# A change to a kernel

A Trainium2 kernel in Tile. Each change is traced through the code before it is run; then its result is given, and at the end why.

## The inputs

The reference program's inputs, by name, type and shape:

~~~text
x: float32 [3125, 256]
src: int32 [103125]
dst: int32 [103125]
edge_attr_16: float32 [103125, 16]
edge_attr_4: float32 [103125, 4]
L0_gnn_Wp: float32 [256, 256]
L0_gnn_a_src: float32 [1, 8, 32]
L0_gnn_a_trg: float32 [1, 8, 32]
L0_gnn_Wskip: float32 [256, 256]
L0_gnn_bias: float32 [256]
L0_mix_Wqkv: float32 [256, 768]
L0_mix_Wproj: float32 [256, 256]
L0_mix_bproj: float32 [256]
L0_mix_ln_g: float32 [256]
L0_mix_ln_b: float32 [256]
L0_mix_Wg1: float32 [256, 64]
L0_mix_bg1: float32 [64]
L0_mix_Wg2: float32 [64, 256]
L0_mix_bg2: float32 [256]
L0_ffn_gamma: float32 [256]
L0_ffn_beta: float32 [256]
L0_ffn_Wr: float32 [256, 8]
L0_ffn_br: float32 [8]
L0_ffn_W1: float32 [8, 256, 512]
L0_ffn_b1: float32 [8, 512]
L0_ffn_W2: float32 [8, 512, 256]
L0_ffn_b2: float32 [8, 256]
L1_gnn_W1: float32 [4, 64, 256]
L1_gnn_a1: float32 [4, 128]
L1_gnn_W2: float32 [256, 256]
L1_gnn_a2: float32 [512]
L1_mix_Wq: float32 [256, 256]
L1_mix_Wk: float32 [256, 256]
L1_mix_Wv: float32 [256, 256]
L1_mix_Wm: float32 [256, 256]
L1_mix_W1: float32 [512, 512]
L1_mix_W2: float32 [512, 256]
L1_mix_g1: float32 [256]
L1_mix_b1: float32 [256]
L1_mix_g2: float32 [256]
L1_mix_b2: float32 [256]
L1_ffn_sW1: float32 [256, 256]
L1_ffn_sb1: float32 [256]
L1_ffn_sW2: float32 [256, 128]
L1_ffn_sb2: float32 [128]
L1_ffn_sW3: float32 [128, 256]
L1_ffn_sb3: float32 [256]
L1_ffn_eW1: float32 [4, 256, 128]
L1_ffn_eb1: float32 [4, 128]
L1_ffn_eW2: float32 [4, 128, 64]
L1_ffn_eb2: float32 [4, 64]
L1_ffn_eW3: float32 [4, 64, 256]
L1_ffn_eb3: float32 [4, 256]
L1_ffn_gW: float32 [256, 4]
L1_ffn_gb: float32 [4]
L2_gnn_W: float32 [256, 256]
L2_gnn_att_src: float32 [4, 64]
L2_gnn_att_dst: float32 [4, 64]
L2_gnn_bias: float32 [256]
L2_gnn_gamma: float32 [256]
L2_gnn_beta: float32 [256]
L2_mix_Wq: float32 [256, 256]
L2_mix_Wkv: float32 [512, 256]
L2_mix_Wproj: float32 [256, 256]
L2_mix_bproj: float32 [256]
L2_ffn_Wr: float32 [256, 8]
L2_ffn_br: float32 [8]
L2_ffn_W1: float32 [8, 256, 256]
L2_ffn_b1: float32 [8, 256]
L2_ffn_g1: float32 [8, 256]
L2_ffn_be1: float32 [8, 256]
L2_ffn_m1: float32 [8, 256]
L2_ffn_v1: float32 [8, 256]
L2_ffn_W2: float32 [8, 256, 256]
L2_ffn_b2: float32 [8, 256]
L2_ffn_g2: float32 [8, 256]
L2_ffn_be2: float32 [8, 256]
L2_ffn_m2: float32 [8, 256]
L2_ffn_v2: float32 [8, 256]
L2_ffn_Wo: float32 [8, 256, 256]
L2_ffn_bo: float32 [8, 256]
L3_gnn_W_n: float32 [256, 256]
L3_gnn_attn_l: float32 [8, 32, 4]
L3_gnn_attn_r: float32 [8, 32, 4]
L3_gnn_attn_m: float32 [8, 16, 4]
L3_mix_kln_weight: float32 [8, 1, 32]
L3_mix_kln_bias: float32 [8, 1, 32]
L3_mix_vln_weight: float32 [8, 1, 32]
L3_mix_vln_bias: float32 [8, 1, 32]
L3_ffn_W1: float32 [256, 1024]
L3_ffn_b1: float32 [1024]
L3_ffn_Wg: float32 [1024, 8]
L3_ffn_bg: float32 [8]
L3_ffn_Wd: float32 [8, 1024, 256]
L3_ffn_bd: float32 [8, 256]
~~~

## The kernel

This version passes the check below. Parts that the changes do not touch are left out, as marked.

~~~python
from contextlib import ExitStack
from itertools import chain
import numpy as np
import concourse.bacc as bacc
import concourse.bass as bass
import concourse.tile as tile
from concourse import mybir
from concourse.bass_utils import run_bass_kernel_spmd
F32 = mybir.dt.float32
BF16 = mybir.dt.bfloat16
I32 = mybir.dt.int32
I16 = mybir.dt.int16
U8 = mybir.dt.uint8
AF = mybir.ActivationFunctionType
OP = mybir.AluOpType
AX = mybir.AxisListType
PSUM = bass.MemoryType.PSUM
DRAM = bass.MemoryType.DRAM
P = 128
N = 3125
TP = 125
NT = N // TP
C = 256
KC = C // P
# ... lines 25 to 32 left out
NS = -(-N // P)
# ... lines 34 to 50 left out
GROUPS = [(0, 4), (4, 4), (8, 4), (12, 4), (16, 3), (19, 3), (22, 3)]
def dview(ap, offset, dims):
    return bass.AP(tensor=ap.tensor, offset=ap.offset + offset, ap=[list(d) for d in dims])
class Net:
# ... lines 55 to 59 left out
        self.dram = ctx.enter_context(tc.tile_pool(name="dram", bufs=1, space=DRAM))
        self.norms = ctx.enter_context(tc.tile_pool(name="norms", bufs=7))
# ... lines 62 to 64 left out
        self.ident = c.tile([P, P], F32, name="ident")
        nc.vector.tensor_scalar(self.ident, d, 0.0, None, op0=OP.is_equal)
# ... lines 67 to 76 left out
        self.eps5 = c.tile([P, 1], F32, name="eps5")
# ... lines 78 to 195 left out
        self.has = c.tile([TP, NT], F32, name="has")
# ... lines 197 to 253 left out
    def transposed(self, psum, out, src, scale=None, shift=None, groups=GROUPS):
        nc = self.nc
        for i, (t0, nt) in enumerate(groups):
            for k in range(KC):
                p = psum.tile([P, 4, TP], F32, name="p_tr")
                for t in range(nt):
                    nc.tensor.transpose(p[:, t, :], src[:, t0 + t, k * P:(k + 1) * P], self.ident[:TP, :TP])
                o = out[:, k, t0 * TP:(t0 + nt) * TP]
                q = p[:, :nt, :].rearrange("p t n -> p (t n)")
                if scale is not None:
                    nc.vector.tensor_scalar(o, q, scale[:, k:k + 1], shift[:, k:k + 1], op0=OP.mult, op1=OP.add)
                elif (i + k) % 2:
                    nc.vector.tensor_copy(o, q)
                else:
                    nc.scalar.activation(o, q, AF.Copy)
    def weight(self, pool, name, rows=C):
# ... lines 270 to 275 left out
    def gnn_loads(self, pool, name, EC, wt=None):
        nc = self.nc
        w = pool.tile([P, KC, C + 2 * EC], F32, name="gw_" + name)
        nc.sync.dma_start(w[:, :, :C], self.ins[name + "_w"].rearrange("(k p) f -> p k f", p=P))
        wt = pool.tile([P, KC, C], F32, name="gwt_" + name) if wt is None else wt
        nc.scalar.dma_start(wt, self.ins[name + "_wt"].rearrange("(k p) f -> p k f", p=P))
        a = pool.tile([P, KC, 2 * EC], F32, name="ga_" + name)
        nc.sync.dma_start(a, self.ins[name + "_a"].rearrange("(k p) f -> p k f", p=P))
        return w, wt, a
    def gnn_products(self, loaded, psum, EC, tag):
        nc = self.nc
        w, wt, a = loaded
        for m in range(KC):
            p = psum.tile([P, 512], F32, name=tag)[:, :2 * EC]
            for k in range(KC):
                nc.tensor.matmul(p, wt[:, k, m * P:(m + 1) * P], a[:, k, :], start=(k == 0), stop=(k == KC - 1))
            nc.vector.tensor_copy(w[:, m, C:], p)
        return w
# ... lines 294 to 326 left out
        with tc.tile_pool(name="zero", bufs=1) as c:
# ... lines 328 to 336 left out
    def gnn_edges(self, name, H, EC, slope, masked=False):
# ... lines 338 to 436 left out
    def gnn_gather(self, att, sums, carry, H, eps=None, loop_slope=None):
# ... lines 438 to 520 left out
    def vec(self, pool, name, rows=C):
# ... lines 522 to 539 left out
    def experts(self, pool, name, E, rows, queues=None):
# ... lines 541 to 549 left out
    def moments(self, src, group):
        nc = self.nc
        t0, nt = group
        mv = self.norms.tile([TP, 4, 2], F32, name="mv")
        for t in range(nt):
            st = self.norms.tile([TP, nc.vector.BN_STATS_DIM], F32, name="bn_st")
            nc.vector.bn_stats(st, src[:, t0 + t, :])
            nc.vector.bn_aggr(mv[:, t, :], st)
        return mv
    def normed(self, out, src, group, mv):
        nc = self.nc
        t0, nt = group
        rstd = self.norms.tile([TP, 4], F32, name="rstd")
# ... lines 563 to 570 left out
        t0, nt = group
        mv = w.tile([TP, 4, 2], F32, name="mv")
# ... lines 573 to 576 left out
        rstd = w.tile([TP, 4], F32, name="rstd")
# ... lines 578 to 584 left out
        _, n, E = v.shape
# ... lines 586 to 590 left out
        one = pool.tile([TP, n, E], F32, name="one_" + tag)
# ... lines 592 to 599 left out
        _, n, E = v.shape
# ... lines 601 to 607 left out
        w1 = pool.tile([TP, n], F32, name="w1")
        nc.vector.tensor_scalar(w1, w2, 1.0, None, op0=OP.add)
# ... lines 610 to 619 left out
        _, n, E = v.shape
# ... lines 621 to 628 left out
        _, n, E = p.shape
# ... lines 630 to 646 left out
        _, n, E = wf.shape
# ... lines 648 to 655 left out
    def mm(self, p, pairs):
        for i, (a, b) in enumerate(pairs):
            self.nc.tensor.matmul(p, a, b, start=(i == 0), stop=(i == len(pairs) - 1))
# ... lines 659 to 680 left out
            gate = c.tile([P, KC, N], F32, name="gate")
# ... lines 682 to 698 left out
            inv = c.tile([P, KC], F32, name="inv")
# ... lines 700 to 751 left out
        bias = c.tile([P, C], F32, name="bias_row")
# ... lines 753 to 757 left out
        wskip, bias = weights
        for t in range(t0, t0 + nt):
            p = ps.tile([P, 4, P], F32, name="p_o").rearrange("p a b -> p (a b)")[:TP, :C]
# ... lines 761 to 768 left out
        w1 = self.experts(c, "L0_ffn_W1", E, C)
# ... lines 770 to 804 left out
    def keys_values(self, c, w, x, xn, xT, wkv, work, add=lambda i: None):
        nc, tc = self.nc, self.tc
        kv = c.tile([P, KC, P + 4], F32, name="kv")
        with tc.tile_pool(name="la1", bufs=1, space=PSUM) as ps1, tc.tile_pool(name="la4", bufs=3, space=PSUM) as ps, \
                tc.tile_pool(name="lat", bufs=2, space=PSUM) as pst:
# ... lines 810 to 842 left out
        qs = []
# ... lines 844 to 851 left out
        rows = w.tile([TP, 4, C], F32, name="msg_row", bufs=1)
# ... lines 853 to 872 left out
        wkv = c.tile([P, KC, 2 * C], F32, name="wkv")
# ... lines 874 to 876 left out
    def mix1(self, x, xn, xT, work=iter(()), results=None, wkv=None):
# ... lines 878 to 928 left out
            def ask(i):
                asked[i] = self.queries(w, ps, xT, wq, *GROUPS[i])
# ... lines 931 to 975 left out
    def elu(self, w, att, t0=0, nt=NT):
# ... lines 977 to 980 left out
    def elu_parts(self, w, att):
        nc = self.nc
        es = {}
        def scaled(t, p, inv):
# ... lines 985 to 994 left out
        def finish(t):
            nc.vector.scalar_tensor_tensor(att[:, t, :], es.pop(t), 1.0, att[:, t, :], op0=OP.min, op1=OP.add)
        return scaled, finish
    def elu_turned(self, minus, xT, att, t0, nt, ps):
        nc = self.nc
        half = nt // 2
        for a, na in ((t0, half), (t0 + half, nt - half)):
            for k in range(KC):
                p = ps.tile([P, 512], F32, name="p_o")
                for t in range(na):
                    nc.tensor.transpose(p[:, t * TP:(t + 1) * TP], att[:, a + t, k * P:(k + 1) * P], self.ident[:TP, :TP])
                nc.scalar.activation(xT[:, k, a * TP:(a + na) * TP], p[:, :na * TP], AF.Identity, bias=minus, scale=1.0)
                yield
    def ffn1_weights(self, c):
        nc = self.nc
        E = 4
        s1, s2, s3 = (self.weight(c, f"L1_ffn_sW{i}", rows=r) for i, r in ((1, 256), (2, 256), (3, 128)))
        sb1, sb2 = self.vec(c, "L1_ffn_sb1"), self.vec(c, "L1_ffn_sb2", rows=P)
        e1 = self.experts(c, "L1_ffn_eW1", E, C)
        e2 = self.experts(c, "L1_ffn_eW2", E, P)
        eb1 = self.vecs(c, "L1_ffn_eb1", E, P)
        e3 = c.tile([P, E // 2, C], F32, name="e3")
        nc.scalar.dma_start(e3, self.ins["L1_ffn_eW3"].rearrange("(j i) p f -> (i p) j f", i=2))
        eb2 = c.tile([P, E // 2], F32, name="eb2")
        with nc.allow_non_contiguous_dma("256 words"):
            nc.scalar.dma_start(eb2, dview(self.ins["L1_ffn_eb2"], 0, [[1, P], [P, E // 2]]))
        b3 = c.tile([E + 1, C], F32, name="b3")
        nc.sync.dma_start(b3[:E], self.ins["L1_ffn_eb3"])
        nc.sync.dma_start(b3[E:], dview(self.ins["L1_ffn_sb3"], 0, [[0, 1], [1, C]]))
        own = c.tile([E + 1, E // 2, 2, 64], F32, name="own")
        nc.gpsimd.iota(own, pattern=[[2, E // 2], [1, 2], [0, 64]], base=0, channel_multiplier=-1, allow_small_or_imprecise_dtypes=True)
        nc.vector.tensor_scalar(own, own, 0.0, None, op0=OP.is_equal)
# ... lines 1027 to 1033 stand in the diff
            c = s.enter_context(tc.tile_pool(name="f1", bufs=1))
            w = s.enter_context(tc.tile_pool(name="f1w", bufs=2))
            wr = s.enter_context(tc.tile_pool(name="f1r", bufs=3))
            ps = s.enter_context(tc.tile_pool(name="f1p", bufs=2, space=PSUM))
            s1, s2, s3, sb1, sb2, e1, e2, e3, eb1, eb2, b3, own, gw, gb = weights
            wfs, h1s, h2s, turns, hs, pairs = ({} for _ in range(6))
            def span(i):
# ... lines 1041 to 1047 stand in the diff
                wfs[i] = wr.tile([TP, nt, E + 1], F32, name="wf_1")
                nc.vector.memset(wfs[i][:, :, E:], 1.0)
                nc.vector.tensor_copy(wfs[i][:, :, :E], wf)
            def turn(i):
                n, _ = span(i)
                p = ps.tile([P, 512], F32, name="p_tr")[:E + 1]
                for t in range(GROUPS[i][1]):
                    nc.tensor.transpose(p[:, t * TP:(t + 1) * TP], wfs[i][:, t, :], self.ident[:TP, :TP])
                turns[i] = wr.tile([E + 1, 512], F32, name="wf_t")
                nc.scalar.activation(turns[i][:, :n], p[:, :n], AF.Copy)
            def shared1(i):
                n, cs = span(i)
                h1s[i] = w.tile([P, KC, 512], F32, name="h1")
                for m in range(KC):
                    p = ps.tile([P, 512], F32, name="p_tr")
                    self.mm(p[:, :n], [(s1[:, k, m * P:(m + 1) * P], xT[:, k, cs]) for k in range(KC)])
                    nc.scalar.activation(h1s[i][:, m, :n], p[:, :n], AF.Relu, bias=sb1[:, m:m + 1], scale=1.0)
            def shared2(i):
                n, _ = span(i)
                h1 = h1s.pop(i)
# ... lines 1068 to 1070 left out
                nc.scalar.activation(h2s[i][:, :n], p[:, :n], AF.Relu, bias=sb2[:, 0:1], scale=1.0)
            def first(i, j):
                n, cs = span(i)
                for e in (2 * j, 2 * j + 1):
                    p = ps.tile([P, 512], F32, name="p_tr")
                    self.mm(p[:, :n], [(e1[:, e, k, :], xT[:, k, cs]) for k in range(KC)])
                    hs[i, e] = w.tile([P, 512], F32, name="h1e")
                    nc.scalar.activation(hs[i, e][:, :n], p[:, :n], AF.Relu, bias=eb1[:, e, :], scale=1.0)
            def second(i, j):
                n, _ = span(i)
# ... lines 1081 to 1083 left out
                for u in range(2):
                    nc.tensor.matmul(p[64 * u:64 * u + 64, :n], e2[:, 2 * j + u, 0, :], hs.pop((i, 2 * j + u))[:, :n], start=True, stop=True)
                pair = pairs[i, j] = w.tile([P, 512], F32, name=f"pair{j}")
                nc.scalar.activation(pair[:, :n], p[:, :n], AF.Relu, bias=eb2[:, j:j + 1], scale=1.0)
                nc.vector.tensor_mul(pair[:, :n], pair[:, :n], g[:, :n])
            def third(i, a, b):
                t0, nt = GROUPS[i]
                for t in range(a, min(b, nt)):
                    ts = slice(t * TP, (t + 1) * TP)
                    q = ps.tile([TP, C], F32, name="p_y")
# ... lines 1094 to 1100 stand in the diff
            with tc.manual_schedule(engines={mybir.EngineType.PE}):
                columns(0)
                gate(0)
                for i in range(len(GROUPS) + 1):
# ... lines 1105 to 1109 left out
    def gnn2_out(self, x, xn, att, weights, t0=0, nt=NT):
        nc = self.nc
        for b in range(t0, t0 + nt, 2):
            n = min(2, t0 + nt - b)
            bias, gamma, beta = (r[:, None, :].to_broadcast([TP, n, C]) for r in weights)
# ... lines 1115 to 1118 left out
            mv = self.moments(a, (0, n))
            yield
            self.normed(a, a, (0, n), mv)
# ... lines 1122 to 1136 left out
    def gnn2_blocks(self, x, xn, att, weights, t0, nt):
        nc = self.nc
        for b in range(t0, t0 + nt, 3 if nt == 6 else 4):
# ... lines 1140 to 1145 left out
            mv = self.moments(a, (0, n))
            yield
            rstd = self.norms.tile([TP, 4], F32, name="rstd")
# ... lines 1149 to 1159 left out
    def mix2(self, x, xn, xT, work=iter(()), last=None):
        nc, tc = self.nc, self.tc
        with ExitStack() as s:
            c = s.enter_context(tc.tile_pool(name="m2", bufs=1))
            w = s.enter_context(tc.tile_pool(name="m2w", bufs=2))
            wq, wkv, wproj = (self.weight(c, "L2_mix_" + n) for n in ("Wq", "Wkv", "Wproj"))
# ... lines 1166 to 1199 left out
        nc.scalar.activation(var, var, AF.Sqrt, bias=eps, scale=1.0)
# ... lines 1201 to 1214 left out
        w1, w2, wo = ws
# ... lines 1216 to 1220 left out
        t0, nt = GROUPS[0]
        self.layernorm(xn, x, GROUPS[0])
        for k in range(KC):
            p = ps.tile([P, 4, TP], F32, name="p_o")
# ... lines 1225 to 1227 left out
    def ffn2(self, x, xn, xT, weights, tail=None, between=None):
        nc, tc = self.nc, self.tc
        E = 8
        with ExitStack() as s:
            w = s.enter_context(tc.tile_pool(name="f2w", bufs=2, reuse_waits="tile"))
            ws = s.enter_context(tc.tile_pool(name="f2r", bufs=3, reuse_waits="tile"))
# ... lines 1234 to 1251 left out
            def first(i, e):
                t0, nt = GROUPS[i]
                mid[i, e] = layer(i, e, 0, [xT[:, k, t0 * TP:(t0 + nt) * TP] for k in range(KC)])
# ... lines 1255 to 1315 left out
        H, D = 8, 32
# ... lines 1317 to 1320 left out
        whole = p_kv.rearrange("p m f -> p (m f)")
        nc.tensor.matmul(whole, zero[:, :P], zero, start=True, stop=False)
        for t0, nt in GROUPS:
# ... lines 1324 to 1369 left out
        for t0 in range(0, NT, 2):
# ... lines 1371 to 1383 left out
        w1 = self.weight(c, "L3_ffn_W1")
# ... lines 1385 to 1422 left out
        with self.tc.tile_pool(name="xt_p", bufs=4, space=PSUM) as ps:
            self.transposed(ps, xT, xn)
    def attend(self, name, xT, H, EC, slope, masked=False):
        self.gnn_nodes(name, xT, H, EC)
        return self.gnn_edges(name, H, EC, slope, masked)
class Dense(Net):
# ... lines 1429 to 1538 left out
    def begin(self, pool, x, xn, xT):
        nc, tc = self.nc, self.tc
        self.ctx_d = self.dram.tile([P, KC * (P + 1)], F32, name="ctx_d")
        with ExitStack() as s:
            c = s.enter_context(tc.tile_pool(name="c0", bufs=1))
            w = s.enter_context(tc.tile_pool(name="c0w", bufs=2))
            pst = s.enter_context(tc.tile_pool(name="c0t", bufs=2, space=PSUM))
# ... lines 1546 to 1567 left out
        wkv = c.tile([P, KC, 2 * C], F32, name=name)
# ... lines 1569 to 1589 left out
        with self.tc.tile_pool(name="foldp", bufs=1, space=PSUM) as ps1:
# ... lines 1591 to 1602 left out
        inv = c.tile([P, KC], F32, name="inv")
# ... lines 1604 to 1618 left out
    def columns(self, t):
        return max(0, t * TP * 33 // P - MARGIN), min(NE, -(-(t + 1) * TP * 33 // P) + MARGIN)
    def counts(self, pieces, later):
# ... lines 1622 to 1624 left out
        B = 10
        with ExitStack() as s:
# ... lines 1627 to 1629 left out
            wf = s.enter_context(tc.tile_pool(name="cntf", bufs=1))
# ... lines 1631 to 1731 left out
                gate = w.tile([P, KC, 512], F32, name="gate")
# ... lines 1733 to 1749 left out
    def nodes(self, c, name, H):
        HW = C + H
        return (c.tile([P, NS, HW + 31], F32, name="zs"), c.tile([P, NS, H], F32, name="bar"),
                self.dram.tile([H, N], F32, name="q_" + name))
    def logs(self, c, name, H):
        return c.tile([P, 2, NS, H], F32, name="log_s"), self.dram.tile([H, N], F32, name="log_" + name)
    def node_pieces(self, nodes, name, xT, H, slope, w, ps, logs=None, bias=None, gw=None):
        nc = self.nc
        zs, bar, q_d = nodes
        D = C // H
        HW = H * (D + 1)
        if gw is None:
            gw = self.gnn_weight(w, ps, name, H, "p_a")
# ... lines 1763 to 1768 left out
        for t0, nt in GROUPS:
# ... lines 1770 to 1776 left out
                e = w.tile([P, KC, 512], F32, name="gate")[:H, 0, :nt * TP]
# ... lines 1778 to 1780 left out
            while at < NS and min((at + 1) * P, N) <= (t0 + nt) * TP:
# ... lines 1782 to 1784 left out
                self.mm(p[:n], [(xT[:, k, t * P:t * P + n], gw[:, k, :C + H]) for k in range(KC)])
                zh = zs[:n, t, :HW].rearrange("p (h d) -> p h d", h=H)
                ph = p[:n, :C].rearrange("p (h d) -> p h d", h=H)
                if bias is None:
                    nc.scalar.activation(zh[:, :, :D], ph, AF.Copy)
# ... lines 1790 to 1792 left out
                yield t0 + nt + (4 if at < NS and min((at + 1) * P, N) > (t0 + nt) * TP else 0)
        nc.scalar.activation(bar, es, AF.Exp, scale=slope - 1.0)
        if logs:
            nc.gpsimd.tensor_copy(logs[0][:, 0], es)
            nc.gpsimd.tensor_scalar(logs[0][:, 1], es, slope - 1.0, None, op0=OP.mult)
        nc.scalar.activation(es, es, AF.Exp)
        nc.vector.tensor_scalar(es, es, 2.0 ** -30, None, op0=OP.mult)
        yield
        for h in range(H):
            zh = zs[:, :, h * (D + 1):(h + 1) * (D + 1)]
            nc.vector.tensor_mul(zh[:, :, :D], zh[:, :, :D], es[:, :, h:h + 1].to_broadcast([P, NS, D]))
# ... lines 1804 to 1815 stand in the diff
            work = self.node_pieces(nodes, name, xT, H, slope, w, ps, bias=bias, gw=gw)
            mix(work)
            for _ in work:
                pass
        return nodes
    def weigh(self, w, q, bar, a, n, K, width=875):
        pt = w.tile([P, width], F32, name="pt")
        self.nc.vector.scalar_tensor_tensor(pt[:K, :n], q, bar, a[:K, :n], op0=OP.max, op1=OP.mult)
        return pt
    def count_tile(self, w, t, d0, n, loops, width=875):
        nc = self.nc
        K = min(P, N - t * P)
        a = w.tile([P, width], U8, name="a")
        nc.sync.dma_start(a[:K, :n], self.count_d[t, :K, d0:d0 + n])
        if loops:
            lo, hi = max(t * P, d0), min(t * P + K, d0 + n)
            if lo < hi:
                nc.vector.tensor_add(a[:K, lo - d0:hi - d0], a[:K, lo - d0:hi - d0], self.ident[:K, lo - t * P:hi - t * P])
        return a, K
    def dense_pairs(self, att, nodes, then):
        nc, tc = self.nc, self.tc
        H, D = 8, 32
        W = D + 1
        zs, bar, q_d, log_s, log_d = nodes
        ENGINES = {mybir.EngineType.PE, mybir.EngineType.DVE, mybir.EngineType.Activation, mybir.EngineType.Pool, mybir.EngineType.SP}
        with ExitStack() as s:
            def room(name, bufs, **kw):
                return s.enter_context(tc.tile_pool(name=name, bufs=bufs, reuse_waits="tile", **kw))
            wq, wa, wp, wo, we = room("daq", 2), room("daa", 5), room("dap", 5), room("dao", 2), room("dae", 2)
            in_loop = s.enter_context(ExitStack())
            ps_q, ps_n, ps_f, ps_t = (in_loop.enter_context(tc.tile_pool(name=n, bufs=bufs, space=PSUM, reuse_waits="tile"))
                                      for n, bufs in (("dapq", 1), ("dapn", 2), ("dapf", 3), ("dapt", 1)))
            turns, ends = [], []
            M = 4
# ... lines 1850 to 1858 left out
            def turned(o, k, wait, write):
                for _ in range(wait):
                    yield
                p = ps_t.tile([P, 4, P], F32, name="p_o")[:TP]
# ... lines 1863 to 1866 left out
                inv = wo.tile([TP, 4, 2], F32, name="inv")[:, :k]
# ... lines 1868 to 1877 left out
            def near_rows(u):
                c, h = near[u]
                qs[u] = wq.tile([P, nq], F32, name="q_head")
# ... lines 1881 to 1888 left out
                pt = pts[n] = wp.tile([P, 2, M * TP], F32, name="pt")
# ... lines 1890 to 1933 left out
            def far_sums(m):
                u, t = divmod(m, NS)
                K = min(P, N - t * P)
# ... lines 1937 to 1952 left out
            qs, counts, pts, here, accs, logs, fars, far_pts, far_accs = ({} for _ in range(9))
            with tc.manual_schedule(engines=ENGINES):
# ... lines 1955 to 1963 left out
                for n in range(NN + 1):
# ... lines 1965 to 1971 left out
                    if m <= NF and n >= 4 * m:
                        if m < NF:
# ... lines 1974 to 1976 left out
                            v, k = divmod(m, NS)
                            if k == NS - 1 and v + 1 < H // 2:
# ... lines 1979 to 1986 left out
                while turns or ends:
                    piece()
                in_loop.close()
                last = s.enter_context(tc.tile_pool(name="dapl", bufs=8, space=PSUM, reuse_waits="tile"))
# ... lines 1991 to 2006 stand in the diff
                for t in range(nt + bool(finish)):
                    if t < nt:
                        b, at = divmod(t, half)
                        p = ps.tile([P, 512], F32, name="p_o")[:TP, :3 * P].rearrange("p (i f) -> p i f", i=3)
                        for i, o in enumerate(os):
                            nc.tensor.transpose(p[:, i, :], o[:, b, at * TP:(at + 1) * TP], self.ident)
                    if t and finish:
                        finish(t0 + t - 1)
                    yield
                    if t < nt:
                        inv = wo.tile([TP, 4], F32, name="inv", bufs=2)
                        nc.vector.tensor_scalar(inv, p[:, 2, :].rearrange("p (i j) -> p i j", j=32)[:, :, 0], 1e-30, None, op0=OP.max)
                        nc.vector.reciprocal(inv, inv)
                        scaled(t0 + t, p, inv)
# ... lines 2021 to 2023 left out
            def ask(c, i0):
                t0, nt = chunks[c]
                d0, n = t0 * TP, nt * TP
                for i in range(i0, i0 + 2):
# ... lines 2028 to 2034 stand in the diff
                for c, (t0, nt) in enumerate(chunks):
                    d0, n = t0 * TP, nt * TP
                    half = (nt + 1) // 2
                    banks = [(0, half * TP), (half * TP, n)]
                    qs = queries.pop(t0)
                    acc = [ps1.tile([P, 2, 512], F32, name=f"acc{i}") for i in range(3)]
                    for t in range(NS):
                        a, K = self.count_tile(wa, t, d0, n, loops)
                        pts = [self.weigh(wp, qs[i][:K, :n], bar[:K, t, i:i + 1], a, n, K) for i in range(4)]
                        st = dict(start=(t == 0), stop=(t == NS - 1))
                        for i0 in (0, 2):
                            for b, (b0, b1) in enumerate(banks):
                                for i in range(i0, i0 + 2):
                                    for f in (0, 32):
                                        r = 64 * (i % 2) + f
                                        nc.tensor.matmul(acc[i // 2][r:r + 32, b, :b1 - b0], zs[:K, t, i * W + f:i * W + f + 32],
                                                         pts[i][:K, b0:b1], **st)
                        for b, (b0, b1) in enumerate(banks):
                            for i in range(4):
                                z = i * W + D
                                nc.tensor.matmul(acc[2][32 * i:32 * i + 32, b, :b1 - b0],
# ... lines 2056 to 2061 stand in the diff
                    if t0 + nt < NT:
                        ask(c + 1, 2)
                    os = []
                    for i, p in enumerate(acc):
                        o = wo.tile([P, 2, 512], F32, name=f"o{i}")
                        for b, (b0, b1) in enumerate(banks):
                            nc.scalar.activation(o[:, b, :b1 - b0], p[:, b, :b1 - b0], AF.Copy)
                        os.append(o)
# ... lines 2070 to 2075 stand in the diff
                    pass
                work = then(t0, nt, ps)
                if early:
# ... lines 2079 to 2110 stand in the diff
        src = c.tile([P, NE], I32, name="src_i")
        nc.sync.dma_start(src, ins["src_t"])
        dst = c.tile([P, NE], F32, name="dst_f")
        attn_m = c.tile([P, EC], F32, name="attn_m")
        for q in range(4):
            nc.sync.dma_start(attn_m[32 * q:32 * q + 16, :], ins["L3_gnn_attn_m"])
        gw = c.tile([P, KC, C + 2 * EC], F32, name="gw3")
        with ExitStack() as s:
# ... lines 2119 to 2123 left out
            nc.gpsimd.tensor_copy(gw, self.gnn_weight(w, ps, "g3", EC))
            dst_d = self.dram.tile([1, NE2 * P], I16, name="dst_row16")
# ... lines 2126 to 2130 left out
        return src, dst, attn_m, gw, c.tile([TP, NT, EC], F32, name="er"), dst_d
    def edge_attention(self, x, xT, weights, pieces, then):
        nc, tc, ins = self.nc, self.tc, self.ins
        H, D, EC = 8, 32, 32
        HW = H * (D + 1)
        W = HW + EC
        src, dst, attn_m, gw, er, dst_d = weights
        table = self.dram.tile([N, W], F32, name="tab3")
        with ExitStack() as s:
            with ExitStack() as s2:
                wz = s2.enter_context(tc.tile_pool(name="eaz", bufs=1))
# ... lines 2142 to 2152 left out
            wz = s.enter_context(tc.tile_pool(name="eg", bufs=3))
            w = s.enter_context(tc.tile_pool(name="ew", bufs=2))
            wt = s.enter_context(tc.tile_pool(name="et", bufs=1))
            ps = s.enter_context(tc.tile_pool(name="ep", bufs=1, space=PSUM))
            pst = s.enter_context(tc.tile_pool(name="ept", bufs=2, space=PSUM))
            ps3 = s.enter_context(tc.tile_pool(name="ep3", bufs=2, space=PSUM))
            near = ps.tile([P, 256], F32, name="near")
            iota, node = near[:, :TP], near[:TP, 128:128 + NT]
            near_e = ps.tile([P, 4, SC, H], F32, name="near_e")
            nc.vector.tensor_copy(iota, self.iota[:, :TP])
            node_sb = w.tile([TP, NT], F32, name="node")
            nc.gpsimd.iota(node_sb, pattern=[[TP, NT]], base=0, channel_multiplier=1, allow_small_or_imprecise_dtypes=True)
            nc.vector.tensor_copy(node, node_sb)
            work = [pieces(wt, pst)]
# ... lines 2167 to 2175 left out
            rows, efs, masks, zs, hots, ohs, terms, acc, done = ({} for _ in range(9))
            def load(i):
                c0, n = steps[i]
                rows[i] = w.tile([TP, SC * P], I16, name="row", bufs=4)
                self.part_dma(nc.sync, rows[i], dview(dst_d, c0 * P, [[0, TP], [1, SC * P]]))
                efs[i] = w.tile([P, 2 * P], F32, name="ef", bufs=4)
                nc.sync.dma_start(efs[i], ins["edge16_s"][i])
                masks[i] = w.tile([P, SC, 4], F32, name="mask", bufs=5)
                nc.sync.dma_start(masks[i][:, :n, :], ins["edge4_t"][:, c0:c0 + n, :])
# ... lines 2185 to 2253 left out
                        inv = w.tile([TP, H], F32, name="inv")
# ... lines 2255 to 2289 left out
    def route(self, c, one, nj):
        nc, tc = self.nc, self.tc
        _, T, E = one.shape
        node = c.tile([P, nj], I32, name="node_of")
# ... lines 2294 to 2387 left out
        w1 = self.weight(c, "L3_ffn_W1")
# ... lines 2389 to 2395 left out
        turned = b[:, 2 * Q + 3 * C:2 * Q + 3 * C + KC * 3 * TP].rearrange("p (k n) -> p k n", k=KC)
# ... lines 2397 to 2408 left out
        w1, b1, wg, bg = weights
        n = nt * TP
        _, xn, xT = room
        mv = w.tile([TP, nt, 2], F32, name="mv")
# ... lines 2413 to 2416 left out
        rstd = w.tile([TP, nt], F32, name="rstd")
# ... lines 2418 to 2447 left out
        _, one = self.first_max(w, prob, "1")
# ... lines 2449 to 2465 left out
    def routed3(self, ones, hid_d, parts, out):
        nc, tc = self.nc, self.tc
        E, F = 8, 8
        NJ = (N + E * (P - 1)) // P
        y_d = self.dram.tile([N + NJ * P, C], F32, name="y_d")
# ... lines 2471 to 2482 left out
            def rows(j):
                hr = hrs[j] = w.tile([P, HID + 1 + C], F32, name="hid_tile", bufs=4)
                nc.gpsimd.indirect_dma_start(out=hr, out_offset=None, in_=hid_d,
                                             in_offset=bass.IndirectOffsetOnAxis(ap=node[:, j:j + 1], axis=0))
                hts[j] = w.tile([P, F, P], F32, name="hid_t", bufs=2)
                for i in range(2):
                    p = ps.tile([P, 4, P], F32, name="p_t")
                    for f in range(4):
                        nc.tensor.transpose(p[:, f, :], hr[:, (4 * i + f) * P:(4 * i + f + 1) * P], self.ident)
                    if i:
                        nc.vector.tensor_copy(hts[j][:, 4:, :], p)
                    else:
                        nc.scalar.activation(hts[j][:, :4, :], p, AF.Copy)
# ... lines 2496 to 2525 left out
        wskip, bias = skip
        wr, br, g, b, ones, share = gate
        ts = slice(t0, t0 + nt)
        mv = w.tile([TP, 9, 2], F32, name="mv")
# ... lines 2530 to 2533 left out
                ys[k] = ps.tile([P, 512], F32, name="p_o")[:TP, :C]
# ... lines 2535 to 2552 left out
        rstd = w.tile([TP, 9], F32, name="rstd")
# ... lines 2554 to 2559 left out
        side = w.tile([P, 512], F32, name="side", bufs=2)
# ... lines 2561 to 2569 left out
                p = ps.tile([P, 512], F32, name="p_o")
# ... lines 2571 to 2575 left out
            p = ps.tile([P, 512], F32, name="p_o")[:E, :na * TP]
# ... lines 2577 to 2582 left out
        p = ps.tile([P, 4, P], F32, name="p_o")[:TP]
# ... lines 2584 to 2610 left out
        w1 = c.tile([P, KC, 2, E, C], F32, name="w1_0")
# ... lines 2612 to 2621 left out
    def routed0(self, x, xn, xT, xn_d, gate, weights, next_weights):
        nc, tc = self.nc, self.tc
        E = 8
        NJ = (2 * N + E * (P - 1)) // P
        y_d = self.dram.tile([2 * N + NJ * P, C], F32, name="y0_d")
        _, _, g, b, ones, share = gate
        w1, w2, b1, b2 = weights
        with ExitStack() as s:
# ... lines 2630 to 2640 left out
            def rows(j, k):
                if not k:
                    pxs[j] = ps.tile([P, KC, P], F32, name="p_x")
                    xts[j] = w.tile([P, KC, P], F32, name="x_t")
                nc.tensor.transpose(pxs[j][:, k, :], xrs[j][:, k * P:(k + 1) * P], self.ident)
                nc.vector.tensor_scalar(xts[j][:, k, :], pxs[j][:, k, :], g[:, k:k + 1], b[:, k:k + 1], op0=OP.mult, op1=OP.add)
            def first(j):
                mat[j] = nc.values_load(mats[0:1, j:j + 1], engines=(mybir.EngineType.PE, mybir.EngineType.DVE), min_val=0, max_val=(E - 1) * C)
                p = ps.tile([P, 2, C], F32, name="p_h")
                for i in range(2):
                    self.mm(p[:, i, :], [(xts[j][:, k, :], w1v[:, k, i, bass.ds(mat[j], C)]) for k in range(KC)])
                hs[j] = w.tile([P, 2, C], F32, name="h")
                for i in range(2):
                    nc.vector.tensor_add(hs[j][:, i, :], p[:, i, :], b1v[:, i, bass.ds(mat[j], C)])
                nc.scalar.activation(hs[j], hs[j], AF.Gelu)
# ... lines 2656 to 2677 left out
    def results0(self, pool, y_d, share, x, xn):
        nc = self.nc
        landed = {}
        def load(i):
            t0, nt = GROUPS[i]
            landed[i] = xn[:, t0:t0 + nt, :], pool.tile([TP, 4, C], F32, name="y_in")[:, :nt, :]
            for r, y in enumerate(landed[i]):
                own = y_d[r * N:(r + 1) * N, :].rearrange("(p t) f -> p t f", p=TP)
                self.part_dma(nc.gpsimd if r else nc.sync, y, own[:, t0:t0 + nt, :])
        def add(i):
            t0, nt = GROUPS[i]
            for r, y in enumerate(landed[i]):
# ... lines 2690 to 2692 left out
        return load, add
    def scatter(self, y_d, to, j, y, group):
        st = self.nc.gpsimd.indirect_dma_start(out=y_d, out_offset=bass.IndirectOffsetOnAxis(ap=to[:, j:j + 1], axis=0),
                                               in_=y, in_offset=None)
        self.tc.declare_no_dep(st.ins, group=group, reason="each place has a row of its own")
        self.tc.add_to_no_dep_group(group, st.ins)
    def run(self, x_in, out):
        nc, tc = self.nc, self.tc
# ... lines 2701 to 2707 stand in the diff
        for i, (t0, nt) in enumerate(((0, 4), (4, 4), (8, 8), (16, 9))):
            self.part_dma(nc.scalar if i % 2 else nc.sync, x[:, t0:t0 + nt, :], x_v[:, t0:t0 + nt, :])
        out_v = out.rearrange("(t p) c -> p t c", p=TP)
        self.begin(pool, x, xn, xT)
        ok = nc.values_load(self.ok[0:1, 0:1], min_val=0, max_val=1)
        with tc.If(ok > 0) as either:
            with ExitStack() as late:
# ... lines 2715 to 2717 left out
    def layers(self, x, xn, xT, out, late):
        nc, tc = self.nc, self.tc
        xn_d = self.dram.tile([N, C], F32, name="xn_d")
        with tc.tile_pool(name="hold", bufs=1) as hold:
            with tc.tile_pool(name="skip", bufs=1) as sp:
                held = []
                s = ExitStack()
                da = s.enter_context(tc.tile_pool(name="da", bufs=1))
                nodes = self.nodes(da, "g0", 8) + self.logs(da, "g0", 8)
                self.counts(lambda c, w: self.mix0_pieces(x, xn, xT, nodes, c, w),
                            lambda: held.extend((self.gnn0_weights(sp), self.gate0_weights(sp, hold))))
                skip, gate = held
                self.dense_pairs(xn, nodes, lambda w, ps, t0, nt: self.outputs0(w, ps, x, xn, xT, xn_d, skip, gate, t0, nt))
                s.close()
                pre = ExitStack()
                with tc.tile_pool(name="ffn0", bufs=1, reuse_waits="tile") as wp:
                    weights = self.routed0_weights(wp)
                    ready = []
                    def following(ps):
                        if ready:
                            return self.gnn_products(ready[0], ps, 4, "p_q"), ready[1]
# ... lines 2739 to 2755 stand in the diff
        att = rp.tile([TP, NT, C], F32, name="att")
        gw = [self.row(rp, "L2_gnn_" + n) for n in ("gamma", "beta")]
        with tc.tile_pool(name="node2", bufs=1) as ap:
            nodes = self.beside(ap, "g2", xT, 4, 0.2, lambda work: self.mix2(x, xn, xT, work, gw[-1]), self.row(ap, "L2_gnn_bias", P))
            tail = self.dense(nodes, lambda t, p, inv: self.gnn2_scaled(att, t, p, inv),
                              lambda t0, nt, ps: self.gnn2_blocks(x, xn, att, gw, t0, nt), loops=True,
                              early=lambda ps: self.ffn2_first(x, xn, xT, ps))
        with tc.tile_pool(name="layer3", bufs=1) as lp:
            ones = lp.tile([TP, NT, 8], BF16, name="one_e")
            hid_d = self.dram.tile([N, HID + 1 + C], F32, name="hid_d")
            room = self.room3(xT)
            with tc.tile_pool(name="edges", bufs=1, reuse_waits="tile") as ep:
                rest = []
                def between():
                    right.close()
                    rest.extend((self.edge_weights(ep), self.mix3_weights(ep), self.route3_weights(ep)))
                with tc.tile_pool(name="ffn2", bufs=1, reuse_waits="tile") as wp:
                    self.ffn2(x, xn, xT, self.ffn2_weights(wp, norms), tail, between)
# ... lines 2774 to 2779 left out
    def general(self, x, xn, xT, out):
# ... lines 2781 to 2786 left out
        with tc.tile_pool(name="ffn0", bufs=1) as wp:
            weights = self.ffn0_weights(wp)
# ... lines 2789 to 2796 left out
        with tc.tile_pool(name="elu", bufs=2) as w:
            for _ in self.elu(w, xn):
                pass
        with tc.tile_pool(name="at_p", bufs=2, space=PSUM) as ps:
            self.transposed(ps, xT, xn)
        sums, carry = self.attend("g1b", xT, 1, 1, 0.01)
        with tc.tile_pool(name="ffn1", bufs=1) as wp:
            weights = self.ffn1_weights(wp)
# ... lines 2805 to 2810 left out
        with tc.tile_pool(name="ffn2", bufs=1, reuse_waits="tile") as wp:
            weights = self.ffn2_weights(wp, self.ffn2_norms(wp))
# ... lines 2813 to 2820 left out
        with tc.tile_pool(name="m3", bufs=2) as w, tc.tile_pool(name="m3p", bufs=3, space=PSUM) as ps:
            for _ in self.mix3(w, ps, x, xn, xT, self.mix3_weights(w)):
                pass
        with tc.tile_pool(name="ffn3", bufs=1) as wp:
# ... lines 2825 to 2828 left out
def head_blocks(a):
    H, D, T = a.shape
# ... lines 2831 to 2887 left out
~~~

## The check

Each version is built for the chip and then run in the instruction-level simulator with its race detector on. The run must end, and the outputs must be finite and agree with the reference within bounds. A version can fail by a data race, a semaphore race, a deadlock, NaN or inf, wrong values, a read of memory that it has not written, or a refusal by the build. The simulator fills memory that was never written with NaN and refuses most reads of bytes that still belong to an earlier tile. Tile gives a tile its slot at its first write; tiles of one tag take their slots in the order in which the code first writes them, while other ready work may be reordered; a deadlock over slots is found when the kernel is built.

## Change 1, to the kernel above

~~~diff
--- before.py
+++ after.py
@@ -1027,7 +1027,7 @@
         own = own.rearrange("e j i p -> e j (i p)")
         gw, gb = self.weight(c, "L1_ffn_gW"), self.row(c, "L1_ffn_gb")
         return s1, s2, s3, sb1, sb2, e1, e2, e3, eb1, eb2, b3, own, gw, gb
-    def ffn1(self, x, xn, xT, weights):
+    def ffn1(self, x, xn, xT, weights, turned=0):
         nc, tc = self.nc, self.tc
         E = 4
         with ExitStack() as s:
@@ -1041,7 +1041,8 @@
                 t0, nt = GROUPS[i]
                 return nt * TP, slice(t0 * TP, (t0 + nt) * TP)
             def columns(i):
-                self.transposed(ps, xT, xn, groups=[GROUPS[i]])
+                if i >= turned:
+                    self.transposed(ps, xT, xn, groups=[GROUPS[i]])
             def gate(i):
                 nt = GROUPS[i][1]
                 wf = self.top2(wr, self.softmax(wr, self.scores(wr, ps, xT[:, :, span(i)[1]], nt, gw, gb)))
@@ -1094,7 +1095,7 @@
                     self.mm(q, [(h2s[i][:, ts], s3[:, 0, :])] + [(pairs[i, j][:, ts], e3[:, j, :]) for j in range(E // 2)]
                             + [(turns[i][:, ts], b3)])
                     nc.vector.tensor_add(x[:, t0 + t, :], x[:, t0 + t, :], q)
-            for g in GROUPS:
+            for g in GROUPS[turned:]:
                 self.layernorm(xn, x, g)
             steps = ((0, shared1), (1, lambda i: third(i, 0, 2)), (0, lambda i: first(i, 0)), (1, lambda i: third(i, 2, 4)), (0, turn),
                      (0, shared2), (0, lambda i: second(i, 0)), (0, lambda i: first(i, 1)), (-1, columns), (0, lambda i: second(i, 1)), (-1, gate))
@@ -1804,12 +1805,6 @@
             nc.vector.tensor_copy(zh[:, :, D], es[:, :, h])
             if h % 2:
                 yield
-    def dense_nodes(self, c, name, xT, H, slope):
-        nodes = self.nodes(c, name, H)
-        with self.tc.tile_pool(name="dn", bufs=1) as w, self.tc.tile_pool(name="dnp", bufs=4, space=PSUM) as ps:
-            for _ in self.node_pieces(nodes, name, xT, H, slope, w, ps):
-                pass
-        return nodes
     def beside(self, c, name, xT, H, slope, mix, bias=None, gw=None):
         nodes = self.nodes(c, name, H)
         with self.tc.tile_pool(name="dn", bufs=1) as w, self.tc.tile_pool(name="dnp", bufs=1, space=PSUM) as ps:
@@ -1991,16 +1986,16 @@
                 ends = [then(we, last, n0 + nn, nn), then(we, last, *FAR0)]
                 while ends:
                     ends = [e for e in ends if next(e, self) is not self]
-    def dense(self, nodes, scaled, then, finish=None, loops=False, early=None):
+    def dense(self, nodes, scaled, then, finish=None, loops=False, early=None, first=None, onward=None, **side):
         nc, tc = self.nc, self.tc
         H, D = 4, 64
         W = D + 1
         zs, bar, q_d = nodes
         with ExitStack() as s:
-            wq = s.enter_context(tc.tile_pool(name="daq", bufs=6))
-            wa = s.enter_context(tc.tile_pool(name="daa", bufs=4))
-            wp = s.enter_context(tc.tile_pool(name="dap", bufs=7))
-            wo = s.enter_context(tc.tile_pool(name="dao", bufs=1))
+            wq = s.enter_context(tc.tile_pool(name="daq", **side, bufs=6))
+            wa = s.enter_context(tc.tile_pool(name="daa", **side, bufs=4))
+            wp = s.enter_context(tc.tile_pool(name="dap", **side, bufs=7))
+            wo = s.enter_context(tc.tile_pool(name="dao", **side, bufs=1))
             ps1 = s.enter_context(tc.tile_pool(name="dap1", bufs=1, space=PSUM))
             ps = s.enter_context(tc.tile_pool(name="dapp", bufs=2, space=PSUM))
             def turned(os, t0, nt, half):
@@ -2028,7 +2023,7 @@
                     q = wq.tile([P, 875], F32, name="q_head")
                     nc.scalar.dma_start(q[:, :n], dview(q_d, i * N + d0, [[0, P], [1, n]]))
                     queries.setdefault(t0, []).append(q)
-            work = iter(())
+            work = first(wo, ps) if first else iter(())
             with tc.manual_schedule(engines={mybir.EngineType.PE, mybir.EngineType.DVE, mybir.EngineType.Activation}):
                 for i in (0, 2):
                     ask(0, i)
@@ -2056,6 +2051,8 @@
                                                  zs[:K, t, z:z + 32], pts[i][:K, b0:b1], **st)
                         if t == 12 and t0 + nt < NT:
                             ask(c + 1, 0)
+                        elif t == 12 and onward:
+                            go = onward(wq, wa, wp, wo, ps1, ps)
                         next(work, None)
                     for _ in work:
                         pass
@@ -2070,6 +2067,8 @@
                     work = turned(os, t0, nt, half)
                     if t0 + nt < NT:
                         work = chain(work, then(t0, nt, ps))
+                if onward:
+                    return go(chain(work, then(t0, nt, ps)))
                 if early:
                     early(ps)
                 for _ in work:
@@ -2079,32 +2078,111 @@
                     return work
                 for _ in work:
                     pass
-    def dense_one(self, x, name, xT, slope):
-        nc, tc = self.nc, self.tc
-        with ExitStack() as s:
-            c = s.enter_context(tc.tile_pool(name="da", bufs=1))
-            zs, bar, q_d = self.dense_nodes(c, name, xT, 1, slope)
-            q = c.tile([P, N], F32, name="q_all")
-            nc.scalar.dma_start(q, dview(q_d, 0, [[0, P], [1, N]]))
-            wa = s.enter_context(tc.tile_pool(name="daa", bufs=4))
-            wp = s.enter_context(tc.tile_pool(name="dap", bufs=6))
-            wo = s.enter_context(tc.tile_pool(name="dao", bufs=4))
-            ps = s.enter_context(tc.tile_pool(name="dapp", bufs=2, space=PSUM))
-            for t0, nt in GROUPS:
-                d0, n = t0 * TP, nt * TP
-                acc = [ps.tile([TP, C + 1], F32, name=f"acc{i}") for i in range(nt)]
-                for t in range(NS):
-                    a, K = self.count_tile(wa, t, d0, n, False)
-                    pt = self.weigh(wp, q[:K, d0:d0 + n], bar[:K, t, :], a, n, K)
-                    for i in range(nt):
-                        nc.tensor.matmul(acc[i], pt[:K, i * TP:(i + 1) * TP], zs[:K, t, :C + 1],
-                                         start=(t == 0), stop=(t == NS - 1))
-                for i in range(nt):
-                    inv = wo.tile([TP, 1], F32, name="inv")
-                    nc.vector.tensor_scalar(inv, acc[i][:, C:], 1e-30, None, op0=OP.max)
-                    nc.vector.reciprocal(inv, inv)
-                    nc.vector.scalar_tensor_tensor(x[:, t0 + i, :], acc[i][:, :C], inv, x[:, t0 + i, :],
-                                                   op0=OP.mult, op1=OP.add)
+    def attention_one(self, x, xT, name, slope, w, load):
+        nc = self.nc
+        zs = self.xn_flat[:, :NS * (C + 1)].rearrange("p (t f) -> p t f", f=C + 1)
+        bar, eds = (w.tile([P, NS], F32, name=n) for n in ("bar_1", "ed_1"))
+        shift = w.tile([P, 1], F32, name="shift_1")
+        nc.gpsimd.memset(shift, -30.0 * float(np.log(2.0)))
+        nc.gpsimd.memset(eds, 0.0)
+        q_d = self.dram.tile([1, N], F32, name="q_" + name)
+        gws = []
+        def first(wo, ps):
+            wt = wo.tile([P, 2, 512], F32, name="o2")[:, 0, :].rearrange("p (k f) -> p k f", k=KC)
+            loaded = self.gnn_loads(w, name, 1, wt)
+            yield
+            gws.append(self.gnn_products(loaded, ps, 1, "p_o"))
+            yield
+        def node(t, ps):
+            n = min(P, N - t * P)
+            p = ps.tile([P, 512], F32, name="p_o")[:n, :C + 2]
+            self.mm(p, [(xT[:, k, t * P:t * P + n], gws[0][:, k, :]) for k in range(KC)])
+            e = zs[:n, t, C:]
+            nc.scalar.activation(e, p[:, C:C + 1], AF.Exp, bias=shift[:n], scale=1.0)
+            nc.scalar.activation(bar[:n, t:t + 1], p[:, C:C + 1], AF.Exp, scale=slope - 1.0)
+            nc.vector.tensor_copy(eds[:n, t:t + 1], p[:, C + 1:])
+            nc.scalar.activation(zs[:n, t, :C], p[:, :C], AF.Identity, scale=e)
+        def rows(a, b, ps):
+            p = ps.tile([P, 512], F32, name="p_o")[:b - a, :P]
+            nc.tensor.transpose(p, eds[:, a:b], self.ident)
+            q = w.tile([NS, P], F32, name="q_row")
+            nc.scalar.activation(q[:b - a], p, AF.Exp, scale=1.0 - slope)
+            whole = min(b, N // P)
+            nc.sync.dma_start(q_d[:, a * P:whole * P].rearrange("o (t p) -> (o t) p", p=P), q[:whole - a])
+            if b > whole:
+                nc.sync.dma_start(q_d[:, whole * P:], q[whole - a:b - a, :N - whole * P])
+        known = [0]
+        cuts, ready = [0, 11, NS], 17
+        def nodes(t1, ps):
+            while known[0] < NS and min((known[0] + 1) * P, N) <= t1 * TP:
+                t = known[0]
+                known[0] += 1
+                node(t, ps)
+                yield
+                if t + 1 in cuts:
+                    rows(cuts[cuts.index(t + 1) - 1], t + 1, ps)
+                    yield
+        def onward(wq, wa, wp, wo, ps1, ps):
+            qs = {}
+            def ask(i):
+                t0, nt = GROUPS[i]
+                qs[i] = wq.tile([P, 875], F32, name="q_head")
+                nc.scalar.dma_start(qs[i][:, :nt * TP], dview(q_d, t0 * TP, [[0, P], [1, nt * TP]]))
+            def columns(i):
+                t0, nt = GROUPS[i]
+                mv = self.moments(x, GROUPS[i])
+                yield
+                rstd = self.norms.tile([TP, 4], F32, name="rstd")
+                nc.scalar.activation(rstd[:, :nt], mv[:, :nt, 1], AF.Sqrt, bias=self.eps5[:TP], scale=1.0)
+                yield
+                nc.vector.reciprocal(rstd[:, :nt], rstd[:, :nt])
+                out = wo.tile([P, 2, 512], F32, name=f"o{i % 2}").rearrange("p b n -> p (b n)")[:TP].rearrange("p (t c) -> p t c", c=C)
+                for t in range(nt):
+                    nc.vector.tensor_scalar(out[:, t, :], x[:, t0 + t, :], mv[:, t, 0:1], rstd[:, t:t + 1], op0=OP.subtract, op1=OP.mult)
+                    yield
+                for k in range(KC):
+                    p = ps.tile([P, 512], F32, name="p_o")
+                    for t in range(nt):
+                        nc.tensor.transpose(p[:, t * TP:(t + 1) * TP], out[:, t, k * P:(k + 1) * P], self.ident[:TP, :TP])
+                    nc.scalar.activation(xT[:, k, t0 * TP:(t0 + nt) * TP], p[:, :nt * TP], AF.Copy)
+                    yield
+            ask(0)
+            ask(1)
+            def go(work):
+                pairs = 0
+                for i, (t0, nt) in enumerate(GROUPS):
+                    d0, n = t0 * TP, nt * TP
+                    q = qs.pop(i)
+                    accs = []
+                    for j in range(0, nt, 2):
+                        accs.append(ps1.tile([P, 2, 512], F32, name=f"acc{pairs % 3}"))
+                        pairs += 1
+                    for t in range(NS):
+                        if t == ready and i == 0:
+                            for _ in work:
+                                pass
+                        a, K = self.count_tile(wa, t, d0, n, False)
+                        pt = self.weigh(wp, q[:K, :n], bar[:K, t:t + 1], a, n, K)
+                        for j in range(nt):
+                            nc.tensor.matmul(accs[j // 2][:TP, j % 2, :C + 1], pt[:K, j * TP:(j + 1) * TP], zs[:K, t, :],
+                                             start=(t == 0), stop=(t == NS - 1))
+                        for _ in range(1 if i else 2):
+                            next(work, None)
+                        if t == 8 and i == 0:
+                            load()
+                        if t == 20 and i + 2 < len(GROUPS):
+                            ask(i + 2)
+                    for _ in work:
+                        pass
+                    for j in range(nt):
+                        acc = accs[j // 2][:TP, j % 2, :]
+                        inv = wo.tile([TP, 1], F32, name="inv_1", bufs=4)
+                        nc.vector.tensor_scalar(inv, acc[:, C:C + 1], 1e-30, None, op0=OP.max)
+                        nc.vector.reciprocal(inv, inv)
+                        nc.vector.scalar_tensor_tensor(x[:, t0 + j, :], acc[:, :C], inv, x[:, t0 + j, :], op0=OP.mult, op1=OP.add)
+                    work = columns(i)
+            return go
+        return first, nodes, onward
     def edge_weights(self, c):
         nc, ins = self.nc, self.ins
         EC = 32
@@ -2701,7 +2779,8 @@
         self.setup_dense()
         pool = self.ctx.enter_context(tc.tile_pool(name="x", bufs=1))
         x = pool.tile([TP, NT, C], F32, name="x")
-        self.xn_all = pool.tile([P, NT, C], F32, name="xn")
+        self.xn_flat = pool.tile([P, NT * C + 32], F32, name="xn")
+        self.xn_all = self.xn_flat[:, :NT * C].rearrange("p (t c) -> p t c", c=C)
         xn = self.xn_all[:TP]
         xT = pool.tile([P, KC, N], F32, name="xT")
         x_v = x_in.rearrange("(t p) c -> p t c", p=TP)
@@ -2739,17 +2818,26 @@
                         pp = pre.enter_context(tc.tile_pool(name="pre1", bufs=1, side="right"))
                         ready.extend((self.gnn_loads(pp, "g1", 4, skip[0]), self.keys_values_weight1(pp)))
                     y_d, (gw1, wkv) = self.routed0(x, xn, xT, xn_d, gate, weights, following)
-            with tc.tile_pool(name="da", bufs=1) as c, tc.tile_pool(name="elu", bufs=2) as w:
-                nodes = self.beside(c, "g1", xT, 4, 0.01, lambda work: self.mix1(x, xn, xT, work, (y_d, gate[-1]), wkv), gw=gw1)
+            f1 = ExitStack()
+            with ExitStack() as one:
+                da = ExitStack()
+                nodes = self.beside(da.enter_context(tc.tile_pool(name="da", bufs=1)), "g1", xT, 4, 0.01,
+                                    lambda work: self.mix1(x, xn, xT, work, (y_d, gate[-1]), wkv), gw=gw1)
                 pre.close()
-                minus = w.tile([P, 1], F32, name="minus", bufs=1)
+                w = one.enter_context(tc.tile_pool(name="elu", bufs=2, side="right"))
+                w1 = one.enter_context(tc.tile_pool(name="one", bufs=1, side="right"))
+                minus = w1.tile([P, 1], F32, name="minus")
                 nc.gpsimd.memset(minus, -1.0)
                 scaled, finish = self.elu_parts(w, xn)
-                self.dense(nodes, scaled, lambda t0, nt, ps: self.elu_turned(minus, xT, xn, t0, nt, ps), finish)
-        with tc.tile_pool(name="ffn1", bufs=1) as wp:
-            weights = self.ffn1_weights(wp)
-            self.dense_one(x, "g1b", xT, 0.01)
-            self.ffn1(x, xn, xT, weights)
+                weights = []
+                def load():
+                    da.close()
+                    weights.extend(self.ffn1_weights(f1.enter_context(tc.tile_pool(name="ffn1", bufs=1))))
+                first, later, onward = self.attention_one(x, xT, "g1b", 0.01, w1, load)
+                self.dense(nodes, scaled, lambda t0, nt, ps: chain(self.elu_turned(minus, xT, xn, t0, nt, ps), later(t0 + nt, ps)),
+                           finish, first=first, onward=onward, side="right")
+            self.ffn1(x, xn, xT, weights, len(GROUPS) - 1)
+            f1.close()
         norms = self.ffn2_norms(late.enter_context(tc.tile_pool(name="bn2", bufs=1)))
         right = ExitStack()
         rp = right.enter_context(tc.tile_pool(name="att2", bufs=1, side="right"))
~~~

### Trace

1. Hunks in order.
   - `ffn1` gains `turned=0`; `columns(i)` and the `layernorm` loop skip groups below it.
   - `dense_nodes` is removed.
   - `dense` gains `first`, `onward` and `**side` (pools `daq`, `daa`, `dap`, `dao`). `work` starts as `first(wo, ps)`. At `t == 12` of the last chunk it makes `go`, which runs after the loop.
   - `dense_one` becomes `attention_one`, with `zs` laid over `xn_flat`, tiles `bar_1`, `ed_1`, `shift_1` and `q_row`, DRAM `q_g1b`, and tags `q_head`, `a`, `pt`, `o0..o2`, `acc0..acc2`, `p_o`, `inv_1`.
   - `run` widens `xn` by 32 words.
   - `layers` reorders pools: `da` on the left, closed in `load()`; `elu` and `one` on the right; `ffn1` opened in mid-flight.

2. Size of the overlay. NS is 25, since 24*128 = 3072, and the last tile has 53 rows. `NS * (C + 1)` is 25*257 = 6425 and the tile holds 6400 + 32 = 6432 columns. `xn_all` is still [P, 25, 256]. The view fits.

3. Does writing `zs` tile t destroy attention rows still needed? `node(t)` writes columns t*257 to (t+1)*257, and runs only if `min((known[0] + 1) * P, N) <= t1 * TP`. The `chunks` line is left out. The 875 width means at most 7 tiles a chunk, and `t0 + nt < NT` marks all but the last. For t1 = 7: 875/128 gives tiles 0..5, ending at 1542, below 7*256 = 1792. For t1 = 13: tiles 0..11, ending at 3084, below 3328. For t1 = 19: tiles 0..17, ending at 4626, below 4864. With 6, 12, 18 the ends are 5*257 = 1285, 11*257 = 2827 and 17*257 = 4369, below 1536, 3072 and 4608. Only tiles below t1 are overwritten. `chain(self.elu_turned(...), later(t0 + nt, ps))` puts their transposes first. Both views belong to one tile, so the write-after-read is ordered.

4. Is `xT` complete for a node? It reads columns t*128 to t*128+n, at most t1*125, all written by `elu_turned` up to that chunk. `columns(i)` overwrites `xT` only during group i+1, after all nodes are drained by `t == ready` of group 0.

5. Node arithmetic and operands. `e = zs[:n, t, C:]` is [n, 1], written by Exp and then read as `scale=e` by a later ACT instruction. The Trainium skill's Vector engine page warns that a ScalarE accumulator output taken as the next op's scale can be stale without a semaphore; here both accesses are of a Tile tile, whose read-after-write is tracked and waited on. `shift` and `eds` are memset on Pool first. The 75 unused rows of column 24 of `eds` are thus 0 when the full-height transpose reads them. The factors are exp(es - 30 ln2), bar = exp((slope-1)es), q = exp((1-slope)ed); exp(es)*max(q, bar) is the leaky exponential up to a factor per destination, which the final division cancels.

6. `first`. `gnn_loads(w, name, 1, wt)` puts `wt` in slot `o2`, 256*2 words in one 512-word half times KC, exactly filled. `gnn_products` fills `w[:, m, C:]` before the first `node`, because chunk 0 drains `work`. Chunk 0's own `o2` is written after those matmuls in order. This closes.

7. `rows`. Cuts are 0, 11, 25. Rows(0, 11): transpose [128, 11] to [11, 128], `q[:11]`, DMA to 0..1408. Rows(11, 25): 14 rows, whole = 24, so `q[:13]` to 1408..3072 and `q[13:14, :53]` to 3072..3125. All N words are written once. The second use of the single `q_row` slot waits for the first DMA.

8. Is `q_d` written before it is read? `ask(0)` and `ask(1)` read 0..1000 at t = 12 of the last chunk. Node 10 needs t1 >= 12, which a chunk ending at 12 or 13 (or 14) meets; its generator is drained inside the following chunk, before the last. `ask(2)` reads 1000..1500 at t = 20 of group 0, behind the drain at 17, by which the second `rows` has been issued. Later asks come later still. Is `zs` tile t there for the matmul? Before the drain t reaches 16; the last-but-one chunk leaves at least tiles 0..16. Tiles 17 and later follow the drain.

9. `q_head` ring of 6. The last chunk holds four, the two early asks take the other two, released by the previous chunk's `weigh`s. `ask(2)` at t = 20 takes a slot of the finished last chunk. At i the live ones are i, i+1, i+2. No wait points forward.

10. PSUM. `ps1` holds three 4 KiB tags, 6 banks; `ps` holds 2: eight in all. Each group takes two tags because nt is 4 or 3: group 0 acc0, acc1; group 1 acc2, acc0; group 2 acc1, acc2; group 6 acc0, acc1. The output is `[:TP, j % 2, :C + 1]`, 257 words in its own bank, with start on t = 0 and stop on t = 24. No two open groups share a bank, so none shares a bank and quadrant with another, which the Trainium skill's PSUM page forbids for two groups that both start. The reuse of acc0 in group 1 waits for group 0's DVE reads, which precede group 1's `weigh`s on DVE. No cycle.

11. Does `p_o` with two slots jam? `turned` holds one across a yield, but `work` is a single chain, so no second generator runs between. `node`, `rows` and `columns` finish with their tile before yielding.

12. `columns(i)`. `out` is `o0` or `o1`, viewed [125, 4, 256]. The last chunk's `os` are read by the drained `turned`; `o0` returns at i = 2 after `columns(0)` was drained. It has 2 + nt + 2 = 8 steps in 25 trips. The generator made at i = 6 never runs; `ffn1` with `turned` = 6 does layernorm and transposes for group 6. That pairing is exact. Its write to `xn[:, 22:25]` waits for `zs` readers.

13. `load()` at t = 8 of group 0 closes `da`. Old `zs` and `bar` were last read in the last chunk's matmuls and `weigh`s, all earlier in order; `turned` reads `os` only. The new weight writes wait on those alone. Left is then `hold`, `ffn1`; `one` closes the right side, then `f1.close()` comes before `hold` ends. `between()` already closes a right pool apart from the left ones. `weights` is a list of 14, unpacked to 14 names.

14. Space. The tile growth is 128 bytes; `one` adds about 3 KB (2064 + 512 + small) to the right. `ffn1` weights, roughly 14 KB by the visible shapes, replace the 29.5 KB of `da`. The full total cannot be formed, but the layer-2 `dense` also carries a 25.6 KB `att` beside the same pools.

15. Weighing. The riskiest access is `zs` over live attention output, closed by the condition in `nodes` and the order in `chain`; next is the early `ask(0)`, closed by the cut at 11. Left-out lines (`chunks`, other users of `xn_all`) leave some doubt. No fault was found, so the forecast is that it passes.

Verdict before the run: it passes the check (chance of passing: 82 in 100).

### Result

The version passed the check.

## Why change 1 passed

A near version produced NaN or inf:

~~~text
NonfiniteError: q_g1b_13602 has 64000 nan elements, 100%
~~~

From that version to this one:

~~~diff
--- before.py
+++ after.py
@@ -2113,5 +2113,5 @@
                 nc.sync.dma_start(q_d[:, whole * P:], q[whole - a:b - a, :N - whole * P])
         known = [0]
-        cuts = [0, 17, NS]
+        cuts, ready = [0, 11, NS], 17
         def nodes(t1, ps):
             while known[0] < NS and min((known[0] + 1) * P, N) <= t1 * TP:
@@ -2159,5 +2159,5 @@
                         pairs += 1
                     for t in range(NS):
-                        if t == cuts[1] and i == 0:
+                        if t == ready and i == 0:
                             for _ in work:
                                 pass
~~~

The tightest place is the early read of `q_d`. At `t == 12` of the last chunk, `onward` issues `ask(0)` and `ask(1)`, which read words 0 to 1000 before the last pending generator is drained. Only `rows` writes those words.

`cuts, ready = [0, 11, NS], 17` keeps it right. `rows(0, 11)` follows node 10, whose condition 11*128 = 1408 <= `t1 * TP` holds from t1 = 12, and it writes words 0 to 1408. That generator is exhausted in an earlier chunk, at the latest by its `for _ in work:`. The 875-column width and the result fit this; the `chunks` line is left out.

With `cuts = [0, 17, NS]` the first `rows` follows node 16: 17*128 = 2176 needs t1 >= 18. That belongs to the generator still running in the last chunk. For a chunk of six or seven tiles its 12 steps before the asks all go to `turned`, so the asks are written first. Tile orders accesses as the code writes them, so the read gets DRAM that nothing has written. The message fits: `q_g1b_13602 has 64000 nan elements, 100%`, and 128 partitions times 500 words is 64000, one `ask` of a four-tile group. That this is `ask(0)` is likely, since the message does not name the instruction.

The deciding rule is the code's issue order plus the check's NaN fill.

The trace in hindsight. The forecast was right. Step 8 decided it: "Node 10 needs t1 >= 12" recounts as 1408 <= 1500, and the asks end at 1000, inside 1408. Steps 3 and 8 rested on the left-out `chunks` line, and step 14 on the left-out bodies of the weight loaders. The pass settles for this build the doubts about space, slot order and pool nesting, and shows that tile 10 was emitted in time; it does not show the chip, which is not run. Step 8 did not say that the first cut has an upper limit: a first cut at 17 fails.

To carry over. When a generator's DRAM write is batched at a cut and a read is issued early in the consumer, check that the cut's batch is emitted by a drain placed before that read, not merely that every word is written eventually.
